# Dense features folded into spare rows of the pair product and its weights, with new block scheduling and a reworked output layer

A Trainium2 kernel in raw Bass, reviewed for correctness before it was run.

## The reference

~~~python
import numpy as np
import jax
import jax.numpy as jnp
def _softmax(x, axis=-1):
    return jax.nn.softmax(x, axis=axis)
def _gelu(x):
    return jax.nn.gelu(x, approximate=True)
def _silu(x):
    return jax.nn.silu(x)
def _sigmoid(x):
    return jax.nn.sigmoid(x)
def _layernorm(x, axis=-1, eps=1e-05):
    m = jnp.mean(x, axis=axis, keepdims=True)
    v = jnp.var(x, axis=axis, keepdims=True)
    return (x - m) / jnp.sqrt(v + eps)
def _scatter_add(tgt, idx, src, axis=0):
    return tgt.at[idx].add(src)
def _segment_sum(src, seg, n):
    return jax.ops.segment_sum(src, seg, n)
kernel_name = 'mk_dlrm_tower_d1_rec_r8_578936'
def setup_inputs(seed: int=0):
    np.random.seed(seed)
    _w = jnp.asarray
    def _rec_inputs():
        import jax
        import jax.numpy as jnp
        _tk = jax.random.key(seed)
        dense_ctx = jax.random.normal(jax.random.fold_in(_tk, 190), (1024, 16), jnp.float32)
        ids = jnp.stack([jax.random.randint(jax.random.fold_in(_tk, 200 + f), (1024,), 0, v, jnp.int32) for f, v in enumerate([1250, 125000, 12500, 12500, 1250, 1000, 1000, 125000, 1000, 125000, 12500, 1250, 1250, 1250, 1000, 12500, 1000, 1250, 1250, 1250, 1000, 1250, 1000, 1000, 12500, 1000, 1250, 12500, 1000, 1250, 1000, 1000])], axis=1)
        tbl_0 = 0.05 * jax.random.normal(jax.random.fold_in(_tk, 500 + 0), (1250, 64), jnp.float32)
        tbl_1 = 0.05 * jax.random.normal(jax.random.fold_in(_tk, 500 + 1), (125000, 64), jnp.float32)
        tbl_2 = 0.05 * jax.random.normal(jax.random.fold_in(_tk, 500 + 2), (12500, 64), jnp.float32)
        tbl_3 = 0.05 * jax.random.normal(jax.random.fold_in(_tk, 500 + 3), (12500, 64), jnp.float32)
        tbl_4 = 0.05 * jax.random.normal(jax.random.fold_in(_tk, 500 + 4), (1250, 64), jnp.float32)
        tbl_5 = 0.05 * jax.random.normal(jax.random.fold_in(_tk, 500 + 5), (1000, 64), jnp.float32)
        tbl_6 = 0.05 * jax.random.normal(jax.random.fold_in(_tk, 500 + 6), (1000, 64), jnp.float32)
        tbl_7 = 0.05 * jax.random.normal(jax.random.fold_in(_tk, 500 + 7), (125000, 64), jnp.float32)
        tbl_8 = 0.05 * jax.random.normal(jax.random.fold_in(_tk, 500 + 8), (1000, 64), jnp.float32)
        tbl_9 = 0.05 * jax.random.normal(jax.random.fold_in(_tk, 500 + 9), (125000, 64), jnp.float32)
        tbl_10 = 0.05 * jax.random.normal(jax.random.fold_in(_tk, 500 + 10), (12500, 64), jnp.float32)
        tbl_11 = 0.05 * jax.random.normal(jax.random.fold_in(_tk, 500 + 11), (1250, 64), jnp.float32)
        tbl_12 = 0.05 * jax.random.normal(jax.random.fold_in(_tk, 500 + 12), (1250, 64), jnp.float32)
        tbl_13 = 0.05 * jax.random.normal(jax.random.fold_in(_tk, 500 + 13), (1250, 64), jnp.float32)
        tbl_14 = 0.05 * jax.random.normal(jax.random.fold_in(_tk, 500 + 14), (1000, 64), jnp.float32)
        tbl_15 = 0.05 * jax.random.normal(jax.random.fold_in(_tk, 500 + 15), (12500, 64), jnp.float32)
        tbl_16 = 0.05 * jax.random.normal(jax.random.fold_in(_tk, 500 + 16), (1000, 64), jnp.float32)
        tbl_17 = 0.05 * jax.random.normal(jax.random.fold_in(_tk, 500 + 17), (1250, 64), jnp.float32)
        tbl_18 = 0.05 * jax.random.normal(jax.random.fold_in(_tk, 500 + 18), (1250, 64), jnp.float32)
        tbl_19 = 0.05 * jax.random.normal(jax.random.fold_in(_tk, 500 + 19), (1250, 64), jnp.float32)
        tbl_20 = 0.05 * jax.random.normal(jax.random.fold_in(_tk, 500 + 20), (1000, 64), jnp.float32)
        tbl_21 = 0.05 * jax.random.normal(jax.random.fold_in(_tk, 500 + 21), (1250, 64), jnp.float32)
        tbl_22 = 0.05 * jax.random.normal(jax.random.fold_in(_tk, 500 + 22), (1000, 64), jnp.float32)
        tbl_23 = 0.05 * jax.random.normal(jax.random.fold_in(_tk, 500 + 23), (1000, 64), jnp.float32)
        tbl_24 = 0.05 * jax.random.normal(jax.random.fold_in(_tk, 500 + 24), (12500, 64), jnp.float32)
        tbl_25 = 0.05 * jax.random.normal(jax.random.fold_in(_tk, 500 + 25), (1000, 64), jnp.float32)
        tbl_26 = 0.05 * jax.random.normal(jax.random.fold_in(_tk, 500 + 26), (1250, 64), jnp.float32)
        tbl_27 = 0.05 * jax.random.normal(jax.random.fold_in(_tk, 500 + 27), (12500, 64), jnp.float32)
        tbl_28 = 0.05 * jax.random.normal(jax.random.fold_in(_tk, 500 + 28), (1000, 64), jnp.float32)
        tbl_29 = 0.05 * jax.random.normal(jax.random.fold_in(_tk, 500 + 29), (1250, 64), jnp.float32)
        tbl_30 = 0.05 * jax.random.normal(jax.random.fold_in(_tk, 500 + 30), (1000, 64), jnp.float32)
        tbl_31 = 0.05 * jax.random.normal(jax.random.fold_in(_tk, 500 + 31), (1000, 64), jnp.float32)
        _rk = jax.random.fold_in(_tk, 7)
        W_top1 = 0.0606339 * jax.random.normal(jax.random.fold_in(_tk, 801), (272, 512), jnp.float32)
        W_top2 = 0.0441942 * jax.random.normal(jax.random.fold_in(_tk, 802), (512, 256), jnp.float32)
        W_top3 = 0.0625 * jax.random.normal(jax.random.fold_in(_tk, 803), (256, 1), jnp.float32)
        b_top1 = jnp.zeros((512,), jnp.float32)
        b_top2 = jnp.zeros((256,), jnp.float32)
        return (dense_ctx, ids, tbl_0, tbl_1, tbl_2, tbl_3, tbl_4, tbl_5, tbl_6, tbl_7, tbl_8, tbl_9, tbl_10, tbl_11, tbl_12, tbl_13, tbl_14, tbl_15, tbl_16, tbl_17, tbl_18, tbl_19, tbl_20, tbl_21, tbl_22, tbl_23, tbl_24, tbl_25, tbl_26, tbl_27, tbl_28, tbl_29, tbl_30, tbl_31, W_top1, b_top1, W_top2, b_top2, W_top3)
    dense_ctx, ids, tbl_0, tbl_1, tbl_2, tbl_3, tbl_4, tbl_5, tbl_6, tbl_7, tbl_8, tbl_9, tbl_10, tbl_11, tbl_12, tbl_13, tbl_14, tbl_15, tbl_16, tbl_17, tbl_18, tbl_19, tbl_20, tbl_21, tbl_22, tbl_23, tbl_24, tbl_25, tbl_26, tbl_27, tbl_28, tbl_29, tbl_30, tbl_31, W_top1, b_top1, W_top2, b_top2, W_top3 = _rec_inputs()
    def _L0_rec_setup():
        import jax, jax.numpy as jnp
        import numpy as np
        EMB_DIM = 64
        NUM_FIELDS = 32
        NUM_PAIRS = NUM_FIELDS * (NUM_FIELDS - 1) // 2
        D1 = 256
        BATCH = 256
        key = jax.random.key(seed)
        k1, k2, k3 = jax.random.split(key, 3)
        feat_emb = jax.random.normal(k1, (BATCH, NUM_FIELDS, EMB_DIM), dtype=jnp.float32)
        lim_k = float(np.sqrt(6.0 / (EMB_DIM + EMB_DIM)))
        kernel = jax.random.uniform(k2, (EMB_DIM, NUM_PAIRS, EMB_DIM), minval=-lim_k, maxval=lim_k, dtype=jnp.float32)
        lim_w = float(np.sqrt(6.0 / (NUM_PAIRS + D1)))
        W = jax.random.uniform(k3, (D1, NUM_PAIRS), minval=-lim_w, maxval=lim_w, dtype=jnp.float32)
        b = jnp.zeros((D1,), dtype=jnp.float32)
        return {'feat_emb': feat_emb, 'kernel': kernel, 'W': W, 'b': b}
    _L0_rec_all = _L0_rec_setup()
    _L0_rec_in = {k: v for k, v in _L0_rec_all.items() if k in ('kernel', 'W', 'b')}
    del _L0_rec_all
    return {'dense_ctx': dense_ctx, 'ids': ids, 'tbl_0': tbl_0, 'tbl_1': tbl_1, 'tbl_2': tbl_2, 'tbl_3': tbl_3, 'tbl_4': tbl_4, 'tbl_5': tbl_5, 'tbl_6': tbl_6, 'tbl_7': tbl_7, 'tbl_8': tbl_8, 'tbl_9': tbl_9, 'tbl_10': tbl_10, 'tbl_11': tbl_11, 'tbl_12': tbl_12, 'tbl_13': tbl_13, 'tbl_14': tbl_14, 'tbl_15': tbl_15, 'tbl_16': tbl_16, 'tbl_17': tbl_17, 'tbl_18': tbl_18, 'tbl_19': tbl_19, 'tbl_20': tbl_20, 'tbl_21': tbl_21, 'tbl_22': tbl_22, 'tbl_23': tbl_23, 'tbl_24': tbl_24, 'tbl_25': tbl_25, 'tbl_26': tbl_26, 'tbl_27': tbl_27, 'tbl_28': tbl_28, 'tbl_29': tbl_29, 'tbl_30': tbl_30, 'tbl_31': tbl_31, 'W_top1': W_top1, 'b_top1': b_top1, 'W_top2': W_top2, 'b_top2': b_top2, 'W_top3': W_top3, 'L0_rec_kernel': _L0_rec_in['kernel'], 'L0_rec_W': _L0_rec_in['W'], 'L0_rec_b': _L0_rec_in['b']}
def reference(dense_ctx, ids, tbl_0, tbl_1, tbl_2, tbl_3, tbl_4, tbl_5, tbl_6, tbl_7, tbl_8, tbl_9, tbl_10, tbl_11, tbl_12, tbl_13, tbl_14, tbl_15, tbl_16, tbl_17, tbl_18, tbl_19, tbl_20, tbl_21, tbl_22, tbl_23, tbl_24, tbl_25, tbl_26, tbl_27, tbl_28, tbl_29, tbl_30, tbl_31, W_top1, b_top1, W_top2, b_top2, W_top3, L0_rec_kernel, L0_rec_W, L0_rec_b):
    import jax
    import jax.numpy as jnp
    def _L0_rec_ref(feat_emb, kernel, W, b):
        import jax, jax.numpy as jnp
        import numpy as np
        EMB_DIM = 64
        NUM_FIELDS = 32
        NUM_PAIRS = NUM_FIELDS * (NUM_FIELDS - 1) // 2
        D1 = 256
        BATCH = 256
        num_fields = feat_emb.shape[1]
        rows, cols = np.triu_indices(num_fields, k=1)
        p = feat_emb[:, rows, :]
        q = feat_emb[:, cols, :]
        pij = jnp.einsum('bpe,dpe,bpd->bp', p, kernel, q)
        return pij @ W.T + b
    e = jnp.stack([tbl_0[ids[:, 0]], tbl_1[ids[:, 1]], tbl_2[ids[:, 2]], tbl_3[ids[:, 3]], tbl_4[ids[:, 4]], tbl_5[ids[:, 5]], tbl_6[ids[:, 6]], tbl_7[ids[:, 7]], tbl_8[ids[:, 8]], tbl_9[ids[:, 9]], tbl_10[ids[:, 10]], tbl_11[ids[:, 11]], tbl_12[ids[:, 12]], tbl_13[ids[:, 13]], tbl_14[ids[:, 14]], tbl_15[ids[:, 15]], tbl_16[ids[:, 16]], tbl_17[ids[:, 17]], tbl_18[ids[:, 18]], tbl_19[ids[:, 19]], tbl_20[ids[:, 20]], tbl_21[ids[:, 21]], tbl_22[ids[:, 22]], tbl_23[ids[:, 23]], tbl_24[ids[:, 24]], tbl_25[ids[:, 25]], tbl_26[ids[:, 26]], tbl_27[ids[:, 27]], tbl_28[ids[:, 28]], tbl_29[ids[:, 29]], tbl_30[ids[:, 30]], tbl_31[ids[:, 31]]], axis=1)
    z = _L0_rec_ref(e, L0_rec_kernel, L0_rec_W, L0_rec_b)
    z = z.reshape(z.shape[0], -1)
    h = jnp.concatenate([z, dense_ctx], axis=1)
    h = jnp.maximum(h @ W_top1 + b_top1, 0.0)
    h = jnp.maximum(h @ W_top2 + b_top2, 0.0)
    y = h @ W_top3
    return y
_drawn_inputs = setup_inputs
def setup_inputs(seed=0):
    import zlib
    import numpy as np
    out = dict(_drawn_inputs(seed))
    spreads = {'b_top1': (0.0, 0.1), 'b_top2': (0.0, 0.1), 'L0_rec_b': (0.0, 0.1)}
    factors = {'tbl_0': 3.415,
     'tbl_1': 3.217,
     'tbl_2': 3.405,
     'tbl_3': 3.231,
     'tbl_4': 3.594,
     'tbl_5': 3.265,
     'tbl_6': 3.116,
     'tbl_7': 3.077,
     'tbl_8': 3.344,
     'tbl_9': 2.946,
     'tbl_10': 3.409,
     'tbl_11': 3.097,
     'tbl_12': 3.148,
     'tbl_13': 3.492,
     'tbl_14': 3.197,
     'tbl_15': 3.256,
     'tbl_16': 3.382,
     'tbl_17': 3.08,
     'tbl_18': 3.412,
     'tbl_19': 2.936,
     'tbl_20': 3.023,
     'tbl_21': 3.476,
     'tbl_22': 3.531,
     'tbl_23': 3.113,
     'tbl_24': 3.219,
     'tbl_25': 3.124,
     'tbl_26': 3.24,
     'tbl_27': 3.385,
     'tbl_28': 3.569,
     'tbl_29': 3.36,
     'tbl_30': 3.25,
     'tbl_31': 3.29}
    for name, (base, spread) in spreads.items():
        noise = np.random.default_rng([zlib.crc32(name.encode()), seed]).standard_normal(out[name].shape)
        drawn = base * np.exp(spread * noise) if base else spread * noise
        out[name] = jnp.asarray(drawn.astype(out[name].dtype))
    for name, factor in factors.items():
        out[name] = (out[name] * factor).astype(out[name].dtype)
    return out
~~~

## The kernel before

This version passed the check below.

~~~python
import numpy as np
import concourse.bass as bass
from concourse import mybir
from contextlib import ExitStack
F32 = mybir.dt.float32
F32R = mybir.dt.float32r
I32 = mybir.dt.int32
ALU = mybir.AluOpType
ACT = mybir.ActivationFunctionType
FIELDS, DIM, BATCH, DENSE = 32, 64, 1024, 16
P = 128
ROWS = 512
PASSES = BATCH // ROWS
BT = ROWS // P
BLOCKS = FIELDS // 2
NBLOCKS = PASSES * BLOCKS
UNITS = BLOCKS * BLOCKS
STEPS = UNITS // 2
NSTEPS = PASSES * STEPS
QUADS = STEPS // 2
NQUADS = PASSES * QUADS
CHUNK = 16
CHUNKS = UNITS // CHUNK
QUAD_UNITS = 4
KSLOTS = 8
BUFS = 3
AHEAD = 2
K_AHEAD = 3
XSLOTS = 6
EARLY = 8
Q_UNITS = 64
QUARTERS = UNITS // Q_UNITS
C_OUT, H1, H2 = 256, 512, 256
PAIR_ROWS = QUARTERS * P
def pass_units():
    units = []
    for n in range(BLOCKS):
        if n % 2:
            units += [(2 * n - 1, n - 1), (2 * n + 1, n)]
        for m in range(n):
            units += [(2 * n + 1, m), (2 * n, m)]
    return units
PASS_UNITS = pass_units()
def unit_pairs(unit):
    j, m = unit
    return [(i, j) if i < j else None for i in (2 * m, 2 * m + 1)]
def pij_row(w, half):
    q, v = w // Q_UNITS, w % Q_UNITS
    return P * q + 32 * (v % 4) + 2 * (v // 4) + half
def quad_block(k):
    units = PASS_UNITS[QUAD_UNITS * (k % QUADS):QUAD_UNITS * (k % QUADS + 1)]
    return k // QUADS * BLOCKS + max(j // 2 for j, _ in units)
def block_places():
    first, last = {}, {}
    for k in range(NQUADS):
        for j, _ in PASS_UNITS[QUAD_UNITS * (k % QUADS):QUAD_UNITS * (k % QUADS + 1)]:
            b = k // QUADS * BLOCKS + j // 2
            first.setdefault(b, k)
            last[b] = k
    places = {1: 0}
    for b in range(AHEAD, NBLOCKS):
        places[b] = places[b - 1] + 3
        if b < BLOCKS:
            places[b] = min(places[b], max(b - 1, first[b] - 1))
        if places[b] % (Q_UNITS // QUAD_UNITS) == Q_UNITS // QUAD_UNITS - 1:
            places[b] -= 1
        if b >= XSLOTS:
            places[b] = max(places[b], last[b - XSLOTS] + 1)
        assert places[b] <= first[b]
    return {b: places[b] for b in range(AHEAD, NBLOCKS)}
BLOCK_PLACES = block_places()
assert len(set(BLOCK_PLACES.values())) == len(BLOCK_PLACES)
BLOCK_AT = {k: b for b, k in BLOCK_PLACES.items()}
STARTUP = [("k", 0), ("k", 1), ("x", 0), ("k", 2), ("x", 1)]
CHUNK_AT = {CHUNK // QUAD_UNITS * (c - K_AHEAD): c for c in range(K_AHEAD, CHUNKS)}
def build(nc, dense_t, ids, tables, w_pair, b_pair, w1, b1, w2, b2, w3, kraw, ident_in, sel_in, out):
    k_scratch = nc.dram_tensor("k_split", (CHUNKS, 2, 2, DIM, 1024), F32, kind="Internal").ap()
    ctx = ExitStack()
    with ctx:
        def sb(name, shape, dt=F32):
            return ctx.enter_context(nc.sbuf_tensor(name, shape, dt))
        def sem(name):
            return ctx.enter_context(nc.semaphore(name))
        xt = sb("xt", [P, NBLOCKS * ROWS])
        xr = sb("xr", [P, XSLOTS, 2, 2, ROWS], F32R)
        gathered = [sb(f"gathered{i}", [P, BT, P]) for i in range(2)]
        xsplit = [sb(f"xsplit{i}", [P, 2, ROWS], F32R) for i in range(2)]
        kslot = [sb(f"kslot{i}", [P, QUAD_UNITS, P], F32R) for i in range(KSLOTS)]
        ksplit = [sb(f"ksplit{i}", [P, 2, 1024]) for i in range(2)]
        prod = sb("prod", [P, 4, 2, ROWS])
        pij_sb = [sb(f"pij{p}", [P, QUARTERS, ROWS]) for p in range(PASSES)]
        w_eff = sb("w_eff", [P, QUARTERS, H1])
        b_eff = sb("b_eff", [P, H1 // P])
        b1_sb = sb("b1_sb", [P, H1 // P])
        bp_sb = sb("bp_sb", [P, C_OUT // P])
        ident = sb("ident", [P, P])
        sel = sb("sel", [P, 62])
        idx = sb("idx", [P, BATCH // P, FIELDS], I32)
        def part_of(start, rows, cols):
            return xt[0:rows, start:start + cols], start + cols
        second = BLOCKS * ROWS
        wp_sb, at = part_of(second, P, 2 * PAIR_ROWS)
        w1_sb, at = part_of(at, P, 2 * H1)
        wp_sb = wp_sb.rearrange("p (c n) -> p c n", c=2)
        w1_sb = w1_sb.rearrange("p (c n) -> p c n", c=2)
        assert at <= second + 4 * ROWS
        w1d_sb, at = part_of(0, DENSE, H1)
        w2_sb, at = part_of(at, P, 4 * H2)
        w2_sb = w2_sb.rearrange("p (c n) -> p c n", c=4)
        w3_sb, at = part_of(at, P, 2)
        b2_sb, at = part_of(at, P, 2)
        dense_sb, at = part_of(at, DENSE, BATCH)
        assert at <= second
        TOWER_LOADS = 5
        h1_sb = [xt[:, second + 4 * p * ROWS:second + 4 * (p + 1) * ROWS].rearrange("p (c n) -> p c n", c=4)
                 for p in range(PASSES)]
        h2_sb = [xt[:, second + (8 + 2 * p) * ROWS:second + (10 + 2 * p) * ROWS].rearrange("p (c n) -> p c n", c=2)
                 for p in range(PASSES)]
        y_sb = ksplit[0][0:1, 0, 0:BATCH]
        t_ps = ctx.enter_context(nc.psum_tensor("t_ps", [P, BUFS, 2, ROWS], F32))
        acc = ctx.enter_context(nc.psum_tensor("acc", [P, ROWS], F32))
        tp = ctx.enter_context(nc.psum_tensor("tp", [P, ROWS], F32))
        banks = [t_ps[:, i // 2, i % 2, :] for i in range(2 * BUFS)]
        consts_in = sem("consts_in")
        idx_in = sem("idx_in")
        w_in = sem("w_in")
        block_in = [sem(f"block_in{i}") for i in range(2)]
        transposed = sem("transposed")
        x_hi_done = sem("x_hi_done")
        x_lo_done = sem("x_lo_done")
        x_odd_ready = sem("x_odd_ready")
        x_even_early = sem("x_even_early")
        x_even_ready = sem("x_even_ready")
        kraw_in = [sem(f"kraw_in{i}") for i in range(2)]
        k_hi_done = sem("k_hi_done")
        k_lo_done = sem("k_lo_done")
        k_stored = [sem(f"k_stored{i}") for i in range(2)]
        kslot_in = [sem(f"kslot_in{i}") for i in range(KSLOTS)]
        t_ready = sem("t_ready")
        prod_ready = sem("prod_ready")
        summed = sem("summed")
        pij_ready = sem("pij_ready")
        w_eff_mm = sem("w_eff_mm")
        w_eff_done = sem("w_eff_done")
        tower_in = sem("tower_in")
        mm_done = sem("mm_done")
        act_done = sem("act_done")
        out_done = sem("out_done")
        block = ctx.enter_context(nc.Block())
        @block.sync
        def _(sp):
            def load_raw(c):
                sp.dma_start(ksplit[c % 2][:, 1, :], kraw[c, :, :]).then_inc(kraw_in[c % 2], 16)
            def store_split(c):
                sp.wait_ge(k_lo_done, c + 1)
                for a in range(2):
                    sp.dma_start(k_scratch[c, a, :, :, :].rearrange("s d x -> d s x"),
                                 ksplit[c % 2][64 * a:64 * a + 64, :, :]).then_inc(k_stored[c % 2], 16)
            def load_next_raw(c):
                sp.wait_ge(k_stored[c % 2], 32 * (c // 2 + 1))
                if c + 2 < CHUNKS:
                    load_raw(c + 2)
            def load_slot(k):
                c, v = k % QUADS * QUAD_UNITS // CHUNK, k * QUAD_UNITS % CHUNK
                src = k_scratch[c, v // 8, :, :, P * (v % 8):P * (v % 8 + QUAD_UNITS)]
                sp.dma_start(kslot[k % KSLOTS][:].rearrange("p u n -> p (u n)").bitcast(F32),
                             src.rearrange("s d x -> (s d) x")).then_inc(kslot_in[k % KSLOTS], 16)
            sp.dma_start(idx[:], ids.rearrange("(t p) f -> p t f", p=P)).then_inc(idx_in, 16)
            load_raw(0)
            load_raw(1)
            sp.dma_start(ident[:], ident_in).then_inc(consts_in, 16)
            sp.dma_start(sel[:], sel_in).then_inc(consts_in, 16)
            for dst, src in ((wp_sb, w_pair.rearrange("(c p) n -> p c n", p=P)),
                             (w1_sb, w1[0:C_OUT, :].rearrange("(c p) n -> p c n", p=P)),
                             (bp_sb[:], b_pair), (b1_sb[:], b1)):
                sp.dma_start(dst, src).then_inc(w_in, 16)
            for c in range(K_AHEAD):
                store_split(c)
                load_next_raw(c)
                if c < 2:
                    for k in range(CHUNK // QUAD_UNITS * c, CHUNK // QUAD_UNITS * (c + 1)):
                        load_slot(k)
            for k in range(NQUADS):
                if k in CHUNK_AT:
                    store_split(CHUNK_AT[k])
                if k - 2 in CHUNK_AT:
                    load_next_raw(CHUNK_AT[k - 2])
                if k + KSLOTS < NQUADS:
                    sp.wait_ge(t_ready, 2 * k + 2)
                    load_slot(k + KSLOTS)
                if k == QUADS + 4:
                    sp.wait_ge(prod_ready, STEPS)
                    for dst, src in ((w1d_sb, w1[C_OUT:C_OUT + DENSE, :]),
                                     (w2_sb, w2.rearrange("(c p) n -> p c n", p=P)),
                                     (w3_sb, w3), (b2_sb, b2), (dense_sb, dense_t)):
                        sp.dma_start(dst, src).then_inc(tower_in, 16)
            sp.wait_ge(act_done, PASSES * (4 + 2 + 1))
            sp.dma_start(out, y_sb).then_inc(out_done, 16)
            sp.wait_ge(out_done, 16)
        @block.gpsimd
        def _(pool):
            pool.wait_ge(idx_in, 16)
            for b in range(NBLOCKS):
                p, n = b // BLOCKS, b % BLOCKS
                if b >= 2:
                    pool.wait_ge(transposed, b - 1)
                for t in range(BT):
                    for half in range(2):
                        f = 2 * n + half
                        pool.indirect_dma_start(
                            out=gathered[b % 2][:, t, DIM * half:DIM * (half + 1)], out_offset=None,
                            in_=tables[f],
                            in_offset=bass.IndirectOffsetOnAxis(ap=idx[:, p * BT + t, f:f + 1], axis=0),
                        ).then_inc(block_in[b % 2], 16)
        @block.tensor
        def _(pe):
            def transpose_block(b):
                pe.wait_ge(block_in[b % 2], P * (b // 2 + 1))
                if b:
                    pe.wait_ge(x_hi_done, b)
                for t in range(BT):
                    mm = pe.transpose(tp[:, t * P:(t + 1) * P], gathered[b % 2][:, t, :], ident[:])
                mm.then_inc(transposed, 1)
            def fold_weights(quarters):
                for m in quarters:
                    for c in range(2):
                        pe.matmul(banks[m], wp_sb[:, c, P * m:P * (m + 1)], w1_sb[:, c, :],
                                  start=(c == 0), stop=(c == 1))
            def fold_bias():
                for m in range(H1 // P):
                    for c in range(2):
                        mm = pe.matmul(banks[4][:, m:m + 1], w1_sb[:, c, P * m:P * (m + 1)], bp_sb[:, c:c + 1],
                                       start=(c == 0), stop=(c == 1))
                mm.then_inc(w_eff_mm, 1)
            seen = {}
            def products(k):
                pe.wait_ge(kslot_in[k % KSLOTS], 16 * (k // KSLOTS + 1))
                for s in (2 * k, 2 * k + 1):
                    if s % 2 or s < 2 * BUFS:
                        if s >= BUFS:
                            pe.wait_ge(prod_ready, s - BUFS + 1)
                    for h in range(2):
                        w = 2 * s + h
                        j, m = PASS_UNITS[w % UNITS]
                        b = w // UNITS * BLOCKS + j // 2
                        if b > seen.get(j % 2, -1):
                            seen[j % 2] = b
                            if j % 2:
                                pe.wait_ge(x_odd_ready, b + 1)
                            elif b < EARLY:
                                pe.wait_ge(x_even_early, b + 1)
                            else:
                                pe.wait_ge(x_even_ready, b - EARLY + 1)
                        for part in range(2):
                            mm = pe.matmul(t_ps[:, s % BUFS, h, :], kslot[k % KSLOTS][:, w % QUAD_UNITS, :],
                                           xr[:, b % XSLOTS, j % 2, part, :], start=(part == 0), stop=(part == 1))
                    mm.then_inc(t_ready, 1)
            def sum_over_e(k):
                c = k % (Q_UNITS // QUAD_UNITS)
                if k and c == 0:
                    pe.wait_ge(pij_ready, k * QUAD_UNITS // Q_UNITS)
                pe.wait_ge(prod_ready, 2 * k + 2)
                for g in range(QUAD_UNITS):
                    mm = pe.matmul(acc[32 * g:32 * g + 32, :], sel[:, 30 - 2 * c:62 - 2 * c],
                                   prod[:, 2 * (k % 2) + g // 2, g % 2, :],
                                   start=(c == 0), stop=(c == Q_UNITS // QUAD_UNITS - 1))
                mm.then_inc(summed, 1)
            pe.wait_ge(consts_in, 32)
            pe.wait_ge(w_in, 64)
            fold_weights(range(0, 3))
            transpose_block(0)
            fold_weights(range(3, QUARTERS))
            fold_bias()
            transpose_block(1)
            pe.wait_ge(w_eff_done, 1)
            for k in range(NQUADS):
                if k in BLOCK_AT:
                    transpose_block(BLOCK_AT[k])
                products(k)
                if k:
                    sum_over_e(k - 1)
            sum_over_e(NQUADS - 1)
            count = [0]
            def layer_bank(rows, terms):
                n = count[0]
                count[0] += 1
                if n >= len(banks):
                    pe.wait_ge(act_done, n - len(banks) + 1)
                for k, (w, x) in enumerate(terms):
                    mm = pe.matmul(banks[n % len(banks)][0:rows, :], w, x, start=(k == 0), stop=(k == len(terms) - 1))
                mm.then_inc(mm_done, 1)
            pe.wait_ge(tower_in, 16 * TOWER_LOADS)
            for p in range(PASSES):
                pe.wait_ge(pij_ready, QUARTERS * (p + 1))
                for m in range(4):
                    layer_bank(P, [(w1d_sb[:, P * m:P * (m + 1)], dense_sb[:, p * ROWS:(p + 1) * ROWS])]
                               + [(w_eff[:, c, P * m:P * (m + 1)], pij_sb[p][:, c, :]) for c in range(QUARTERS)])
            for p in range(PASSES):
                pe.wait_ge(act_done, 4 * p + 4)
                for m in range(2):
                    layer_bank(P, [(w2_sb[:, c, P * m:P * (m + 1)], h1_sb[p][:, c, :]) for c in range(4)])
            for p in range(PASSES):
                pe.wait_ge(act_done, 8 + 2 * p + 2)
                layer_bank(1, [(w3_sb[:, c:c + 1], h2_sb[p][:, c, :]) for c in range(2)])
        @block.vector
        def _(dve):
            def split_k(c):
                dve.wait_ge(k_hi_done, c + 1)
                nc.vector.tensor_tensor(ksplit[c % 2][:, 1, :].bitcast(F32R), ksplit[c % 2][:, 1, :],
                                        ksplit[c % 2][:, 0, :], ALU.subtract).then_inc(k_lo_done, 1)
            def split_x(b):
                dve.wait_ge(x_hi_done, b + 1)
                nc.vector.tensor_tensor(xsplit[b % 2][:, 1, :], xt[:, b * ROWS:(b + 1) * ROWS],
                                        xsplit[b % 2][:, 0, :].bitcast(F32), ALU.subtract).then_inc(x_lo_done, 1)
                if b < EARLY:
                    dve.wait_ge(x_lo_done, b + 1)
                    for half in range(2):
                        last = nc.vector.tensor_copy(xr[64 * half:64 * half + 64, b % XSLOTS, 0, :, :],
                                                     xsplit[b % 2][0:64, :, :].bitcast(F32))
                    last.then_inc(x_even_early, 1)
            def multiply(s):
                first, m0 = s // STEPS * BLOCKS, PASS_UNITS[2 * s % UNITS][1]
                m1 = PASS_UNITS[2 * s % UNITS + 1][1]
                start = (first + m0) * ROWS
                if m0 == m1:
                    x = xt[:, start:start + ROWS].unsqueeze(1).to_broadcast([P, 2, ROWS])
                else:
                    x = xt[:, start:start + 2 * ROWS].rearrange("p (h n) -> p h n", h=2)
                dve.wait_ge(t_ready, s + 1)
                if s % 2 == 0 and s >= 4:
                    dve.wait_ge(summed, s // 2 - 1)
                nc.vector.tensor_tensor(prod[:, s % 4, :, :], t_ps[:, s % BUFS, :, :], x, ALU.mult)\
                  .then_inc(prod_ready, 1)
            for kind, n in STARTUP:
                split_x(n) if kind == "x" else split_k(n)
            for k in range(NQUADS):
                b = BLOCK_AT.get(k)
                if b is not None and b < EARLY:
                    split_x(b)
                multiply(2 * k)
                if b is not None and b >= EARLY:
                    split_x(b)
                multiply(2 * k + 1)
                if k in CHUNK_AT:
                    split_k(CHUNK_AT[k])
        @block.scalar
        def _(act):
            def copy(dst, src):
                return nc.scalar.activation(dst, src, ACT.Copy)
            def round_k(c):
                act.wait_ge(kraw_in[c % 2], 16 * (c // 2 + 1))
                copy(ksplit[c % 2][:, 0, :].bitcast(F32R), ksplit[c % 2][:, 1, :]).then_inc(k_hi_done, 1)
            def prepare_x(b):
                act.wait_ge(transposed, b + 1)
                if b == BLOCKS:
                    act.wait_ge(w_eff_mm, 1)
                if b - 2 in range(EARLY):
                    act.wait_ge(x_even_early, b - 1)
                copy(xsplit[b % 2][:, 0, :], tp[:])
                copy(xt[:, b * ROWS:(b + 1) * ROWS], tp[:]).then_inc(x_hi_done, 1)
                act.wait_ge(x_lo_done, b + 1)
                for f in (1, 0) if b >= EARLY else (1,):
                    for half in range(2):
                        last = copy(xr[64 * half:64 * half + 64, b % XSLOTS, f, :, :],
                                    xsplit[b % 2][64 * f:64 * f + 64, :, :].bitcast(F32))
                    last.then_inc(x_odd_ready if f else x_even_ready, 1)
            for kind, n in STARTUP:
                prepare_x(n) if kind == "x" else round_k(n)
                if (kind, n) == ("x", 0):
                    act.wait_ge(w_eff_mm, 1)
                    for m in range(QUARTERS):
                        copy(w_eff[:, m, :], banks[m])
                    for m in range(H1 // P):
                        last = nc.scalar.activation(b_eff[:, m:m + 1], banks[4][:, m:m + 1], ACT.Identity,
                                                    bias=b1_sb[:, m:m + 1])
                    last.then_inc(w_eff_done, 1)
            for k in range(NQUADS):
                if k in CHUNK_AT:
                    round_k(CHUNK_AT[k])
                if k in BLOCK_AT:
                    prepare_x(BLOCK_AT[k])
                if QUAD_UNITS * (k + 1) % Q_UNITS == 0:
                    q = QUAD_UNITS * k // Q_UNITS
                    act.wait_ge(summed, k + 1)
                    copy(pij_sb[q // QUARTERS][:, q % QUARTERS, :], acc[:]).then_inc(pij_ready, 1)
            count = [0]
            def finish(dst, rows, bias):
                n = count[0]
                count[0] += 1
                act.wait_ge(mm_done, n + 1)
                src = banks[n % len(banks)][0:rows, :]
                if bias is None:
                    copy(dst, src).then_inc(act_done, 1)
                else:
                    nc.scalar.activation(dst, src, ACT.Relu, bias=bias).then_inc(act_done, 1)
            act.wait_ge(w_eff_done, 1)
            act.wait_ge(tower_in, 16 * TOWER_LOADS)
            for p in range(PASSES):
                for m in range(4):
                    finish(h1_sb[p][:, m, :], P, b_eff[:, m:m + 1])
            for p in range(PASSES):
                for m in range(2):
                    finish(h2_sb[p][:, m, :], P, b2_sb[:, m:m + 1])
            for p in range(PASSES):
                finish(y_sb[:, p * ROWS:(p + 1) * ROWS], 1, None)
def lay_out(inputs):
    a = {k: np.asarray(v) for k, v in inputs.items()}
    rows, cols = np.triu_indices(FIELDS, k=1)
    number = {(int(i), int(j)): p for p, (i, j) in enumerate(zip(rows, cols))}
    k_in, w_in = a["L0_rec_kernel"], a["L0_rec_W"]
    kraw = np.zeros((CHUNKS, 2, DIM, CHUNK // 2, 2, DIM), k_in.dtype)
    w_pair = np.zeros((C_OUT, PAIR_ROWS), w_in.dtype)
    for w, unit in enumerate(PASS_UNITS):
        c, v = w // CHUNK, w % CHUNK
        for half, pair in enumerate(unit_pairs(unit)):
            if pair is not None:
                kraw[c, v // 8, :, v % 8, half, :] = k_in[:, number[pair], :]
                w_pair[:, pij_row(w, half)] = w_in[:, number[pair]]
    sel = np.zeros((P, 62), np.float32)
    sel[0:64, 30] = 1.0
    sel[64:128, 31] = 1.0
    def columns(x):
        return np.ascontiguousarray(x.reshape(-1, P).T)
    return {
        "dense_t": np.ascontiguousarray(a["dense_ctx"].T), "ids": a["ids"],
        **{f"tbl_{f}": a[f"tbl_{f}"] for f in range(FIELDS)},
        "w_pair": w_pair, "b_pair": columns(a["L0_rec_b"]),
        "w1": a["W_top1"], "b1": columns(a["b_top1"]), "w2": a["W_top2"], "b2": columns(a["b_top2"]),
        "w3": columns(a["W_top3"]), "kraw": kraw.reshape(CHUNKS, P, 1024),
        "ident": np.eye(P, dtype=np.float32), "sel": sel,
    }
def kernel(**inputs):
    import concourse.bacc as bacc
    from concourse.bass_utils import run_bass_kernel_spmd
    arrays = {f"{k}_dram": np.ascontiguousarray(v) for k, v in lay_out(inputs).items()}
    nc = bacc.Bacc("TRN2", target_bir_lowering=False, num_devices=1)
    d = {k[:-5]: nc.dram_tensor(k, v.shape, mybir.dt.from_np(v.dtype), kind="ExternalInput").ap()
         for k, v in arrays.items()}
    out = nc.dram_tensor("y_dram", (1, BATCH), F32, kind="ExternalOutput").ap()
    build(nc, d["dense_t"], d["ids"], [d[f"tbl_{f}"] for f in range(FIELDS)], d["w_pair"], d["b_pair"], d["w1"],
          d["b1"], d["w2"], d["b2"], d["w3"], d["kraw"], d["ident"], d["sel"], out)
    r = run_bass_kernel_spmd(nc, [arrays], core_ids=[0])
    return np.asarray(r.results[0]["y_dram"]).reshape(BATCH, 1)
~~~

## The change

The sixteen diagonal units of each pass leave one unused row each, so the sixteen dense features and their rows of `w1` are copied by DMA into those rows of `pij_sb` and `w_eff`. This removes the separate dense matmul from every first-layer bank. Block transposes are also moved away from the last two quads of each quarter, where the ScalarE is about to wait for the pair sums. The final one-row layer runs both passes interleaved, in two banks and two column tiles, with one completion count.

~~~diff
--- before.py
+++ after.py
@@ -29,8 +29,9 @@
 XSLOTS = 6
 EARLY = 8
 Q_UNITS = 64
 QUARTERS = UNITS // Q_UNITS
+Q_QUADS = Q_UNITS // QUAD_UNITS
 C_OUT, H1, H2 = 256, 512, 256
 PAIR_ROWS = QUARTERS * P
 def pass_units():
     units = []
@@ -46,8 +47,10 @@
     return [(i, j) if i < j else None for i in (2 * m, 2 * m + 1)]
 def pij_row(w, half):
     q, v = w // Q_UNITS, w % Q_UNITS
     return P * q + 32 * (v % 4) + 2 * (v // 4) + half
+FREE_ROWS = [divmod(pij_row(2 * s, 1), P) for s in range(STEPS) if unit_pairs(PASS_UNITS[2 * s])[1] is None]
+assert 2 * len(FREE_ROWS) == DENSE
 def quad_block(k):
     units = PASS_UNITS[QUAD_UNITS * (k % QUADS):QUAD_UNITS * (k % QUADS + 1)]
     return k // QUADS * BLOCKS + max(j // 2 for j, _ in units)
 def block_places():
@@ -61,9 +64,9 @@
     for b in range(AHEAD, NBLOCKS):
         places[b] = places[b - 1] + 3
         if b < BLOCKS:
             places[b] = min(places[b], max(b - 1, first[b] - 1))
-        if places[b] % (Q_UNITS // QUAD_UNITS) == Q_UNITS // QUAD_UNITS - 1:
+        while places[b] % Q_QUADS >= Q_QUADS - 2 and places[b] > places[b - 1] + 1:
             places[b] -= 1
         if b >= XSLOTS:
             places[b] = max(places[b], last[b - XSLOTS] + 1)
         assert places[b] <= first[b]
@@ -103,16 +106,13 @@
         w1_sb, at = part_of(at, P, 2 * H1)
         wp_sb = wp_sb.rearrange("p (c n) -> p c n", c=2)
         w1_sb = w1_sb.rearrange("p (c n) -> p c n", c=2)
         assert at <= second + 4 * ROWS
-        w1d_sb, at = part_of(0, DENSE, H1)
-        w2_sb, at = part_of(at, P, 4 * H2)
+        w2_sb, at = part_of(0, P, 4 * H2)
         w2_sb = w2_sb.rearrange("p (c n) -> p c n", c=4)
         w3_sb, at = part_of(at, P, 2)
         b2_sb, at = part_of(at, P, 2)
-        dense_sb, at = part_of(at, DENSE, BATCH)
-        assert at <= second
-        TOWER_LOADS = 5
+        TOWER_LOADS = 3
         h1_sb = [xt[:, second + 4 * p * ROWS:second + 4 * (p + 1) * ROWS].rearrange("p (c n) -> p c n", c=4)
                  for p in range(PASSES)]
         h2_sb = [xt[:, second + (8 + 2 * p) * ROWS:second + (10 + 2 * p) * ROWS].rearrange("p (c n) -> p c n", c=2)
                  for p in range(PASSES)]
@@ -141,8 +141,9 @@
         summed = sem("summed")
         pij_ready = sem("pij_ready")
         w_eff_mm = sem("w_eff_mm")
         w_eff_done = sem("w_eff_done")
+        dense_in = sem("dense_in")
         tower_in = sem("tower_in")
         mm_done = sem("mm_done")
         act_done = sem("act_done")
         out_done = sem("out_done")
@@ -164,8 +165,13 @@
                 c, v = k % QUADS * QUAD_UNITS // CHUNK, k * QUAD_UNITS % CHUNK
                 src = k_scratch[c, v // 8, :, :, P * (v % 8):P * (v % 8 + QUAD_UNITS)]
                 sp.dma_start(kslot[k % KSLOTS][:].rearrange("p u n -> p (u n)").bitcast(F32),
                              src.rearrange("s d x -> (s d) x")).then_inc(kslot_in[k % KSLOTS], 16)
+            def load_dense(p):
+                sp.wait_ge(pij_ready, QUARTERS * (p + 1))
+                for i, (q, r) in enumerate(FREE_ROWS):
+                    sp.dma_start(pij_sb[p][r:r + 33:32, q, :],
+                                 dense_t[2 * i:2 * i + 2, p * ROWS:(p + 1) * ROWS]).then_inc(dense_in, 16)
             sp.dma_start(idx[:], ids.rearrange("(t p) f -> p t f", p=P)).then_inc(idx_in, 16)
             load_raw(0)
             load_raw(1)
             sp.dma_start(ident[:], ident_in).then_inc(consts_in, 16)
@@ -187,14 +193,20 @@
                     load_next_raw(CHUNK_AT[k - 2])
                 if k + KSLOTS < NQUADS:
                     sp.wait_ge(t_ready, 2 * k + 2)
                     load_slot(k + KSLOTS)
+                if k == 2 * Q_QUADS:
+                    sp.wait_ge(w_eff_done, 1)
+                    for i, (q, r) in enumerate(FREE_ROWS):
+                        sp.dma_start(w_eff[r:r + 33:32, q, :],
+                                     w1[C_OUT + 2 * i:C_OUT + 2 * i + 2, :]).then_inc(dense_in, 16)
+                if k == QUADS + 6:
+                    load_dense(0)
                 if k == QUADS + 4:
                     sp.wait_ge(prod_ready, STEPS)
-                    for dst, src in ((w1d_sb, w1[C_OUT:C_OUT + DENSE, :]),
-                                     (w2_sb, w2.rearrange("(c p) n -> p c n", p=P)),
-                                     (w3_sb, w3), (b2_sb, b2), (dense_sb, dense_t)):
+                    for dst, src in ((w2_sb, w2.rearrange("(c p) n -> p c n", p=P)), (w3_sb, w3), (b2_sb, b2)):
                         sp.dma_start(dst, src).then_inc(tower_in, 16)
+            load_dense(PASSES - 1)
             sp.wait_ge(act_done, PASSES * (4 + 2 + 1))
             sp.dma_start(out, y_sb).then_inc(out_done, 16)
             sp.wait_ge(out_done, 16)
         @block.gpsimd
@@ -280,29 +292,32 @@
                 if k:
                     sum_over_e(k - 1)
             sum_over_e(NQUADS - 1)
             count = [0]
-            def layer_bank(rows, terms):
+            def layer_bank(terms):
                 n = count[0]
                 count[0] += 1
                 if n >= len(banks):
                     pe.wait_ge(act_done, n - len(banks) + 1)
                 for k, (w, x) in enumerate(terms):
-                    mm = pe.matmul(banks[n % len(banks)][0:rows, :], w, x, start=(k == 0), stop=(k == len(terms) - 1))
+                    mm = pe.matmul(banks[n % len(banks)], w, x, start=(k == 0), stop=(k == len(terms) - 1))
                 mm.then_inc(mm_done, 1)
             pe.wait_ge(tower_in, 16 * TOWER_LOADS)
             for p in range(PASSES):
                 pe.wait_ge(pij_ready, QUARTERS * (p + 1))
+                pe.wait_ge(dense_in, 16 * len(FREE_ROWS) * (p + 2))
                 for m in range(4):
-                    layer_bank(P, [(w1d_sb[:, P * m:P * (m + 1)], dense_sb[:, p * ROWS:(p + 1) * ROWS])]
-                               + [(w_eff[:, c, P * m:P * (m + 1)], pij_sb[p][:, c, :]) for c in range(QUARTERS)])
+                    layer_bank([(w_eff[:, c, P * m:P * (m + 1)], pij_sb[p][:, c, :]) for c in range(QUARTERS)])
             for p in range(PASSES):
                 pe.wait_ge(act_done, 4 * p + 4)
                 for m in range(2):
-                    layer_bank(P, [(w2_sb[:, c, P * m:P * (m + 1)], h1_sb[p][:, c, :]) for c in range(4)])
-            for p in range(PASSES):
-                pe.wait_ge(act_done, 8 + 2 * p + 2)
-                layer_bank(1, [(w3_sb[:, c:c + 1], h2_sb[p][:, c, :]) for c in range(2)])
+                    layer_bank([(w2_sb[:, c, P * m:P * (m + 1)], h1_sb[p][:, c, :]) for c in range(4)])
+            pe.wait_ge(act_done, PASSES * (4 + 2))
+            for c in range(2):
+                for p in range(PASSES):
+                    mm = pe.matmul(banks[p][32 * p:32 * p + 1, :], w3_sb[:, c:c + 1], h2_sb[p][:, c, :],
+                                   start=(c == 0), stop=(c == 1))
+            mm.then_inc(mm_done, 1)
         @block.vector
         def _(dve):
             def split_k(c):
                 dve.wait_ge(k_hi_done, c + 1)
@@ -383,27 +398,24 @@
                     q = QUAD_UNITS * k // Q_UNITS
                     act.wait_ge(summed, k + 1)
                     copy(pij_sb[q // QUARTERS][:, q % QUARTERS, :], acc[:]).then_inc(pij_ready, 1)
             count = [0]
-            def finish(dst, rows, bias):
+            def finish(dst, bias):
                 n = count[0]
                 count[0] += 1
                 act.wait_ge(mm_done, n + 1)
-                src = banks[n % len(banks)][0:rows, :]
-                if bias is None:
-                    copy(dst, src).then_inc(act_done, 1)
-                else:
-                    nc.scalar.activation(dst, src, ACT.Relu, bias=bias).then_inc(act_done, 1)
+                nc.scalar.activation(dst, banks[n % len(banks)], ACT.Relu, bias=bias).then_inc(act_done, 1)
             act.wait_ge(w_eff_done, 1)
             act.wait_ge(tower_in, 16 * TOWER_LOADS)
             for p in range(PASSES):
                 for m in range(4):
-                    finish(h1_sb[p][:, m, :], P, b_eff[:, m:m + 1])
+                    finish(h1_sb[p][:, m, :], b_eff[:, m:m + 1])
             for p in range(PASSES):
                 for m in range(2):
-                    finish(h2_sb[p][:, m, :], P, b2_sb[:, m:m + 1])
+                    finish(h2_sb[p][:, m, :], b2_sb[:, m:m + 1])
+            act.wait_ge(mm_done, PASSES * (4 + 2) + 1)
             for p in range(PASSES):
-                finish(y_sb[:, p * ROWS:(p + 1) * ROWS], 1, None)
+                copy(y_sb[:, p * ROWS:(p + 1) * ROWS], banks[p][32 * p:32 * p + 1, :]).then_inc(act_done, 1)
 def lay_out(inputs):
     a = {k: np.asarray(v) for k, v in inputs.items()}
     rows, cols = np.triu_indices(FIELDS, k=1)
     number = {(int(i), int(j)): p for p, (i, j) in enumerate(zip(rows, cols))}
~~~

## The check

The check is the build for the chip, then a run in the instruction-level simulator with its race detector on. The run must end, and the outputs must be finite and agree with the reference within bounds. The ways it can end:

A. it passes
B. a data race: two accesses to the same memory (SBUF, PSUM or DRAM) that nothing orders, a PSUM bank conflict among them
C. a semaphore race: a wait that different increments can meet, or an increment or clear that is not ordered with a wait and can change what the wait sees
D. deadlock or hang: instructions wait on each other for ever, whether the build finds the cycle, the simulator stops, or the run times out
E. NaN or inf turns up in an output or on the way
F. wrong values: finite, but they differ from the reference by more than the check allows
G. a read of memory that was never written or still holds another tile's data, or an access out of bounds
H. the build refuses the kernel: no space, an operand or instruction that the hardware rules do not allow, or a check of the builder such as low-precision accumulation
I. the chip stops the program with an error

## The review, before the run

**Free rows.** `pass_units` puts the two diagonal units of each odd `n` in one step. `FREE_ROWS` therefore has 8 entries, and `2 * len(FREE_ROWS) == DENSE` holds. The second unit's row is 32 higher. The largest `r` is 28 + 1 = 29, so `r:r+33:32` ends at 62 and names two partitions. Source and destination are both [2, 512]. Dense row `2i` meets `w1` row `C_OUT + 2i` on the same `(q, r)`, so the values agree. The partition step of 32 sits in dim 0 of a DMA, not of a compute operand. A small build risk remains in that strided slice.

**Overwrite order.** The `w_eff` rows are written after `sp.wait_ge(w_eff_done, 1)`, which follows ACT's copies. The `pij_sb[p]` rows are written after `pij_ready` reaches `QUARTERS * (p + 1)`, so all four ACT copies of that pass are done. Both orders are safe.

**Block places.** For b = 2 to 31 the new loop gives 1, 2, 3, 5, 8, 11, 13, 16, 19, 22, 25, 28, 29, 32, 35, 38, 43, 49, 57, 64, 67, 70, 73, 76, 77, 80, 83, 86, 89, 92. They are distinct and rising, and none is later than first use. From block 8 on each is strictly before first use, which matters because `split_x` then follows `multiply(2 * k)`. Slot reuse holds: block 21 at quad 64 follows `last[15]` = 63.

At quads 16, 32, 64 and 80 a transpose now follows a quarter's end directly. PE transposes, runs `products(k)`, then sums `k - 1`. ACT copies `acc` and then prepares the block. DVE needs only earlier sums. No cycle was found.

**Other waits.** At SP's k = 70, `t_ready` ≥ 142 already implies `pij_ready` ≥ 4, so `load_dense(0)` does not stall. `tower_in` gets 3 × 16 and is awaited at 48.

**Output layer.** PE waits for `act_done` ≥ 12 before reusing banks 0 and 1. The two accumulation groups lie in different banks, so neither start flag clears the other's bits. `mm_done` reaches 13 and ACT waits for 13. `act_done` reaches 14 and SP waits for 14. `w2_sb` now starts at column 0 of `xt`, still behind `prod_ready` ≥ `STEPS`.

**`dense_in`, the least trusted place.** One semaphore counts three groups of eight DMAs: 128 for `w_eff`, 128 for `load_dense(0)` and 128 for `load_dense(1)`. PE waits with `pe.wait_ge(dense_in, 16 * len(FREE_ROWS) * (p + 2))`, that is 256 and then 384.

The wait for 384 needs everything. The wait for 256 is meant to prove the first two groups, but `load_dense(1)` can already be in flight. SP issues it after `pij_ready` ≥ 8, which needs only PE's last sum and ACT's last copy. PE reaches the wait for 256 right after that same sum. Nothing between SP's k = 70 and its end waits on `dense_in`, so no wait there shows that the increments of `load_dense(0)` have landed before `load_dense(1)` increments. PE's wait for 256 does not hold `load_dense(1)` back either.

For example, 128 + 112 + 16 also meets 256, with the increment for one row pair of `pij_sb[0]` still missing. The Trainium skill's DMA page states that completion is not FIFO per issuing engine, and it warns of this arithmetic when DMAs in flight share a semaphore. Timing probably hides it, since the first load has a whole pass to land, but a race detector asks for order rather than luck.

The older DMA semaphores avoid this. `kslot_in`, `kraw_in`, `k_stored` and `block_in` are split per slot and admit the next group only after the last was awaited. `w_in`, `consts_in` and `tower_in` are awaited only at their full total. Only a detector that treats one queue's DMAs as ordered would let `dense_in` through.

**Numerics.** All fp32, the same terms in another order.

Chances: A 14%, B 5%, C 70%, D 2%, E 1%, F 1%, G 1%, H 5%, I 1%.

Forecast: C

## The result

The version failed with a semaphore race.

~~~text
SemaphoreRace: SP (I-410) increments semaphore 131:dense_in from 256 to 272 and is not ordered after PE (I-3426)'s wait for it >= 256, which can be met by SP (I-194) (incremented it to 16), SP (I-195) (incremented it to 32), SP (I-196) (incremented it to 48), SP (I-197) (incremented it to 64), SP (I-198) (incremented it to 80), SP (I-199) (incremented it to 96), SP (I-200) (incremented it to 112), SP (I-201) (incremented it to 128), SP (I-303) (incremented it to 144), SP (I-304) (incremented it to 160), SP (I-305) (incremented it to 176), SP (I-306) (incremented it to 192), SP (I-307) (incremented it to 208), SP (I-308) (incremented it to 224), SP (I-309) (incremented it to 240), SP (I-310) (incremented it to 256) and also by SP (I-195) (incremented it to 32), SP (I-196) (incremented it to 48), SP (I-197) (incremented it to 64), SP (I-198) (incremented it to 80), SP (I-199) (incremented it to 96), SP (I-200) (incremented it to 112), SP (I-201) (incremented it to 128), SP (I-303) (incremented it to 144), SP (I-304) (incremented it to 160), SP (I-305) (incremented it to 176), SP (I-306) (incremented it to 192), SP (I-307) (incremented it to 208), SP (I-308) (incremented it to 224), SP (I-309) (incremented it to 240), SP (I-310) (incremented it to 256) and this update: on hardware t [cut]
~~~

## The repair

A later version passed the same check. Against the failing version:

~~~diff
--- before.py
+++ after.py
@@ -142,7 +142,8 @@
         pij_ready = sem("pij_ready")
         w_eff_mm = sem("w_eff_mm")
         w_eff_done = sem("w_eff_done")
-        dense_in = sem("dense_in")
+        w_eff_in = sem("w_eff_in")
+        dense_in = [sem(f"dense_in{p}") for p in range(PASSES)]
         tower_in = sem("tower_in")
         mm_done = sem("mm_done")
         act_done = sem("act_done")
@@ -170,7 +171,7 @@
                 sp.wait_ge(pij_ready, QUARTERS * (p + 1))
                 for i, (q, r) in enumerate(FREE_ROWS):
                     sp.dma_start(pij_sb[p][r:r + 33:32, q, :],
-                                 dense_t[2 * i:2 * i + 2, p * ROWS:(p + 1) * ROWS]).then_inc(dense_in, 16)
+                                 dense_t[2 * i:2 * i + 2, p * ROWS:(p + 1) * ROWS]).then_inc(dense_in[p], 16)
             sp.dma_start(idx[:], ids.rearrange("(t p) f -> p t f", p=P)).then_inc(idx_in, 16)
             load_raw(0)
             load_raw(1)
@@ -198,7 +199,7 @@
                     sp.wait_ge(w_eff_done, 1)
                     for i, (q, r) in enumerate(FREE_ROWS):
                         sp.dma_start(w_eff[r:r + 33:32, q, :],
-                                     w1[C_OUT + 2 * i:C_OUT + 2 * i + 2, :]).then_inc(dense_in, 16)
+                                     w1[C_OUT + 2 * i:C_OUT + 2 * i + 2, :]).then_inc(w_eff_in, 16)
                 if k == QUADS + 6:
                     load_dense(0)
                 if k == QUADS + 4:
@@ -302,9 +303,10 @@
                     mm = pe.matmul(banks[n % len(banks)], w, x, start=(k == 0), stop=(k == len(terms) - 1))
                 mm.then_inc(mm_done, 1)
             pe.wait_ge(tower_in, 16 * TOWER_LOADS)
+            pe.wait_ge(w_eff_in, 16 * len(FREE_ROWS))
             for p in range(PASSES):
                 pe.wait_ge(pij_ready, QUARTERS * (p + 1))
-                pe.wait_ge(dense_in, 16 * len(FREE_ROWS) * (p + 2))
+                pe.wait_ge(dense_in[p], 16 * len(FREE_ROWS))
                 for m in range(4):
                     layer_bank([(w_eff[:, c, P * m:P * (m + 1)], pij_sb[p][:, c, :]) for c in range(QUARTERS)])
             for p in range(PASSES):
~~~

## Why

**The cause.** One semaphore, `dense_in`, counted three groups of DMAs. Each group has eight DMAs, since `FREE_ROWS` has eight entries, and each DMA adds 16.

In SP's program order the groups come as follows:
- At `k == 2 * Q_QUADS`, quad 32, the `w_eff` rows are loaded: 0 to 128.
- At `k == QUADS + 6`, quad 70, `load_dense(0)` runs: 128 to 256.
- After the loop, `load_dense(PASSES - 1)` runs: 256 to 384.

PE reads the count with `pe.wait_ge(dense_in, 16 * len(FREE_ROWS) * (p + 2))`, which is 256 for p = 0 and 384 for p = 1. The wait for 384 needs every increment there is. The wait for 256 is meant to need exactly the first sixteen DMAs, but any sixteen completions meet it.

**The message, by count.** I-194 to I-201 carry the count to 128, so they are the `w_eff` loads. I-303 to I-310 carry it to 256, so they are `load_dense(0)`. I-410 takes it from 256 to 272, so it is the seventeenth increment, the first DMA of `load_dense(1)`. The only wait for 256 on `dense_in` is PE's at p = 0.

The tool prints two sets that meet this wait. The first is the intended sixteen DMAs. The second leaves out I-194 and takes I-410 in its place: 15 × 16 + 16 = 256. In that case PE's wait for 256 does not itself prove that the first pair of dense weight rows has landed in `w_eff`.

**Why nothing orders the two.** SP issues I-410 after `sp.wait_ge(pij_ready, QUARTERS * (p + 1))` with p = 1, that is 8. That count needs PE's `sum_over_e(NQUADS - 1)` and ACT's copy after it. PE's wait for 256 stands behind the same sum, with only `tower_in` and `pij_ready` ≥ 4 awaited between. So the increment and the wait both follow the last sum, and neither follows the other. SP itself never waits on `dense_in`, so it does not establish that the increments of the first sixteen DMAs have landed before it starts the last eight.

**The repair.** It gives each group its own semaphore: `w_eff_in`, `dense_in[0]` and `dense_in[1]`. The waits become `pe.wait_ge(w_eff_in, 16 * len(FREE_ROWS))` and `pe.wait_ge(dense_in[p], 16 * len(FREE_ROWS))`, each 128. That is the full total of the semaphore, so only one set of increments can meet the wait: all eight DMAs of that group. A load for pass 1 can no longer stand in for a weight load or a pass-0 load.

This cures the fault rather than silencing the check, because the wait now proves what the matmuls need. SP may still issue `load_dense(1)` early, since its increments go to another semaphore. Placing the `w_eff_in` wait before the loop matters too, as the first matmul already reads the dense rows of `w_eff`.

Every line of the repair serves this split. The block places, the free rows, the strided DMAs and the new output layer stay as they were, and the repaired version passed with them.

**Not settled.** The pass-1 group alone on its own semaphore should also suffice, with the first two groups sharing one that is awaited at its total of 256 (not run). The run shows the race, not wrong output values.

## On a chip

It could do harm on a chip: the Trainium skill's DMA page says that completion is not FIFO per issuing engine and that an HWDGE DMA using k engines has 16 − k of its increment written at once, before any data lands. If these two-partition transfers run with k = 2, as that page's rule suggests, sixteen issued DMAs give 224 early and three more give 42, so the count alone would let a wait for 256 pass with no data landed. The rows not yet written would hold zeros by the code's zero-filled `kraw` and `w_pair`, so dense features would silently drop out of the first layer; the long time between the loads makes this unlikely, and by that page the increment of a later `kslot` load, which PE awaits, lands only after the earlier writes of the same DMA engine, which in this schedule may rule it out; no run on a chip is shown.

## The review in hindsight

The forecast was right. The step that decided it was to write out the three groups as 128 + 128 + 128, and then to ask what holds `load_dense(1)` back until PE's wait for 256 is over. The review found that both sides follow the same last sum and that SP never waits on `dense_in`.

Its example, 128 + 112 + 16, drops a pass-0 row pair. The tool's set drops a `w_eff` row pair instead, which is the same arithmetic with another member missing.

The comparison with `w_in`, `consts_in` and `tower_in`, each awaited only at its full total, already pointed to the form the repair took. One detail was left out: the example counts a DMA as a whole 16, although on HWDGE part of an increment can arrive before the data, which makes the margin in the count thinner than the example suggests.

## What to carry to other kernels

When several groups of DMAs add to one semaphore, list every increment that can be issued before a wait is over, and see whether the wait's value is their whole sum. If it is less, a later group may stand in for an earlier one, and issue order on one engine does not prevent it. Give each group its own semaphore awaited at its full total, or make sure that the later group cannot be issued until the earlier wait has passed. Look for this wherever a change adds a prefetch to a semaphore that an earlier load already uses.
